# A change to a kernel

A Trainium2 kernel in raw Bass. Each change is traced through the code before it is run; then its result is given, and at the end why.

## The inputs

The reference program's inputs, by name, type and shape:

~~~text
x: float32 [6250, 128]
src: int32 [206250]
dst: int32 [206250]
edge_attr_64: float32 [206250, 64]
edge_weight: float32 [206250]
L0_gnn_Wk: float32 [128, 128]
L0_gnn_bk: float32 [128]
L0_gnn_Wm: float32 [128, 128]
L0_gnn_bm: float32 [128]
L0_gnn_Wq: float32 [128, 128]
L0_gnn_bq: float32 [128]
L0_gnn_W1: float32 [128, 128]
L0_gnn_b1: float32 [128]
L0_gnn_gamma: float32 [128]
L0_gnn_beta: float32 [128]
L0_gnn_W2: float32 [128, 128]
L0_gnn_b2: float32 [128]
L1_gnn_Wq: float32 [128, 128]
L1_gnn_bq: float32 [128]
L1_gnn_Wk: float32 [128, 128]
L1_gnn_bk: float32 [128]
L1_gnn_Wv: float32 [128, 128]
L1_gnn_bv: float32 [128]
L1_gnn_We: float32 [64, 8]
L1_gnn_be: float32 [8]
L1_gnn_Wo: float32 [128, 128]
L1_gnn_bo: float32 [128]
L2_gnn_W: float32 [4, 128, 32]
L2_gnn_a_src: float32 [4, 32, 1]
L2_gnn_a_dst: float32 [4, 32, 1]
L3_gnn_W1: float32 [128, 128]
L3_gnn_b1: float32 [128]
L3_gnn_W2: float32 [128, 128]
L3_gnn_b2: float32 [128]
~~~

## The kernel

This version passes the check below. Parts that the changes do not touch are left out, as marked.

~~~python
from contextlib import ExitStack
import concourse.bass as bass
from concourse import mybir
F32 = mybir.dt.float32
I32 = mybir.dt.int32
I16 = mybir.dt.int16
BF16 = mybir.dt.bfloat16
ALU = mybir.AluOpType
ACT = mybir.ActivationFunctionType
AX = mybir.AxisListType
P = 128
N, D, E = 6250, 128, 206250
EF = 64
BPG = 4
NG = -(-N // (P * BPG))
NB = NG * BPG
NPAD = NB * P
GN = BPG * P
# ... lines 19 to 25 left out
C = 2048
LOGC, LOGP = 11, 7
# ... lines 28 to 32 left out
EPS = 1e-5
class Seq:
    def __init__(self, eng, sem, base=0, i=None, per=0):
        self.eng, self.sem, self.base, self.i, self.per, self.k = eng, sem, base, i, per, 0
    def did(self, ins):
        self.k += 1
        ins.then_inc(self.sem, 1)
    def value(self, k):
        return self.base + k if self.i is None else self.i * self.per + (self.base + k)
    def wait(self):
        self.eng.wait_ge(self.sem, self.value(self.k))
    def do(self, ins):
        self.did(ins)
        self.wait()
def group_seq(eng, sem, g, per):
    return Seq(eng, sem, g * per) if isinstance(g, int) else Seq(eng, sem, 0, g, per)
class Line(Seq):
    def __init__(self, eng, sem, total):
        super().__init__(eng, sem, total[0])
        self.total = total
    def did(self, ins):
        super().did(ins)
        self.total[0] += 1
def graph_layers_kernel(nc, A, out):
    with ExitStack() as ctx:
        def sb(name, shape, dt=F32):
            return ctx.enter_context(nc.sbuf_tensor(name, shape, dt))
        sems = {}
        def S(name):
            if name not in sems:
                sems[name] = ctx.enter_context(nc.semaphore(name))
            return sems[name]
# ... lines 65 to 68 left out
        def line(v):
            return Line(v, S("line_steps"), line_total)
        def dram(name, shape, dt=F32):
            return nc.dram_tensor(name, shape, dt).ap()
        psB = ctx.enter_context(nc.psum_tensor("psB", [P, 4, 512], F32))
        psR = ctx.enter_context(nc.psum_tensor("psR", [P, 4, 512], F32))
        psC = psR[:, 0:2, :].rearrange("p a b -> p (a b)")
        psA = psR[:, 2, :]
        psD = psR[:, 3, :]
        near_ps = psB[:, :, :].rearrange("p a b -> p (a b)")
        sum_ps = psR[:, :, :].rearrange("p a b -> p (a b)")
        HEADS_AT = 136 * (K + 1)
        xsb = sb("xsb", [P, NB, D])
        ident = sb("ident", [P, P])
        ones = sb("ones", [P, P])
# ... lines 84 to 90 stand in the diff
        bcat1 = sb("bcat1", [P, 3 * D])
        w1_0 = sb("w1_0", [P, D])
# ... lines 93 to 125 left out
        WORK = 14900
        work = sb("work", [P, WORK])
        at = [0]
# ... lines 129 to 141 left out
        keyin = [work[:, i * C:(i + 1) * C] for i in range(2)]
# ... lines 143 to 151 left out
        X = region[:, 0:C]
        Y = region[:, C:2 * C]
# ... lines 154 to 161 left out
        part_i = sb("part_i", [P, 8], I32)
# ... lines 163 to 176 left out
        hst = sb("hst", [P, BPG, D])
        hst2 = sb("hst2", [P, BPG, D])
        hT = sb("hT", [P, 2, GN])
        tab = sb("tab", [P, BPG, 3 * D])
        ln_s = sb("ln_s", [P, 4, BPG])
        ln_a = sb("ln_a", [P, 4, NB])
# ... lines 183 to 194 left out
        mcar = sb("mcar", [P, 8])
        dwide = work[:, 0:1024]
# ... lines 197 to 204 stand in the diff
        paya_dram = dram("payload_by_dst", [EP, PW])
        q0_t = dram("q0", [NPAD, D])
        k0_t = dram("k0", [NPAD, D])
        qm0_t = dram("qm0", [NPAD, 264])
        q1_t = dram("q1", [NPAD, D])
        kv1_t = dram("kv1", [NPAD, 2 * D])
# ... lines 211 to 217 left out
        class Pass:
            def __init__(self, name, H, dh, soft, tabs, tabd, near, W):
                self.name, self.H, self.dh, self.soft = name, H, dh, soft
                self.tabs, self.tabd, self.near, self.W = tabs, tabd, near, W
                self.o = 0 if name == "pB" else 1
                self.HF = near.shape[1] if near is not None else D
                self.made = 3 if near is not None else 2
                self.F = H * (dh + 1) if soft else D
                self.ps = dram(f"state_{name}", [EP + 1, W])
# ... lines 227 to 245 left out
        PB = Pass("pB", H0, 0, True, k0_t, q0_t, qxb_t, 12)
        PA = Pass("pA", H0, 32, False, qm0_t, k0_t, qxa_t, D)
        P1 = Pass("p1", H1, 16, True, kv1_t, q1_t, qxa_t, 144)
        P2 = Pass("p2", H2, 32, True, h2_t, ed2_t, edx_t, 136)
        P3 = Pass("p3", 1, D, False, x3_t, None, None, D)
# ... lines 251 to 257 stand in the diff
        P3.steps, P3.needs = 3, [("j3_out", 16 * NG)]
        PB.started = [("spread_out", 16 * NN)]
        PA.started = [("spread_out", 32 * NN)]
# ... lines 261 to 263 left out
        def grows(t, g):
            return t[bass.ds(g * GN, GN), :].rearrange("(j p) w -> p j w", p=P)
        def constants_pool(g):
            g.memset(ident[:, :], 0.0).then_inc(S("c_fill"), 1)
# ... lines 268 to 273 left out
            g.iota(nid_i[:, :], [[P, NB]], base=0, channel_multiplier=1).then_inc(S("consts"), 1)
            g.iota(eid_i, [[1, C]], base=0, channel_multiplier=C).then_inc(S("consts"), 1)
            g.iota(part_i[:, :], [[0, 8]], base=0, channel_multiplier=1).then_inc(S("consts"), 1)
# ... lines 277 to 288 left out
        def zeros_sp(sp):
            n = EP // (4 * P)
            sp.dma_start(qxb_t[0:EP, :].rearrange("(p r c) w -> p r (c w)", p=P, c=4),
                         zero_t[:, :].unsqueeze(1).to_broadcast([P, n, 4 * D])).then_inc(S("zeroed"), 16)
            c = T // 13
            sp.dma_start(edx_t[0:EP, :].rearrange("(p r c) w -> p r (c w)", p=P, c=c),
                         zero_t[:, 0:4 * c].unsqueeze(1).to_broadcast([P, 13, 4 * c])).then_inc(S("zeroed"), 16)
        def zeros_chunk_sp(sp, i):
            c = 2 * K // 2
            sp.dma_start(qxa_t[0:EP, :].rearrange("(p r) w -> p (r w)", p=P)[:, bass.ds(i * (2 * K * D), 2 * K * D)].rearrange("p (r w) -> p r w", w=2 * D),
                         zero_t[:, 0:2 * D].unsqueeze(1).to_broadcast([P, c, 2 * D])).then_inc(S("zeroed_a"), 16)
        def padding_dve(v):
            nc.vector.memset(X.bitcast(I32), PADN).then_inc(S("padded"), 1)
# ... lines 302 to 307 stand in the diff
                nc.vector.memset(nt_c[o][:, 0:1], 0.0).then_inc(S("dummies"), 1)
                nc.vector.memset(nt_i[o][:, :], 0).then_inc(S("dummies"), 1)
            nc.vector.memset(nt_b[:, :], 0.0).then_inc(S("dummies"), 1)
            nc.vector.memset(we2[:, :], 0.0).then_inc(S("dummies"), 1)
            nc.vector.memset(pay0[:, :, :], 0.0).then_inc(S("dummies"), 1)
            nc.vector.memset(attr[:, :, :], 0.0).then_inc(S("dummies"), 1)
            nc.vector.memset(pcol_i[:, :], 0).then_inc(S("dummies"), 1)
            nc.vector.memset(pcol_f[:, :], 0.0).then_inc(S("dummies"), 1)
            nc.vector.memset(rst[:, :, :], -BIG).then_inc(S("dummies"), 1)
            nc.vector.memset(dd[:, :, :], -BIG).then_inc(S("dummies"), 1)
            for o in range(2):
                nc.vector.memset(restart[o][:, :, 0:1], -BIG).then_inc(S("dummies"), 1)
            for b in range(2):
# ... lines 321 to 331 stand in the diff
            def load(dst, src):
                n[0] += 1
                sp.dma_start(dst, src).then_inc(S("loaded"), 16)
            def row(name):
                return A[name].rearrange("(a d) -> a d", a=1)
            sp.wait_ge(S("padded"), 4)
            full, rest = E // C, E % C
            with nc.allow_non_contiguous_dma(reason="the edge after each partition's run"):
                sp.dma_start(next_i[0:full - 1, :], A["dst"][0:full * C].rearrange("(p c) -> p c", c=C)[1:full, 0:1]).then_inc(S("ends_in"), 16)
                sp.dma_start(next_i[full - 1:full, :], A["dst"][full * C:full * C + 1].rearrange("(p c) -> p c", p=1)).then_inc(S("ends_in"), 16)
            for name, dst in (("src", X), ("dst", Y)):
                d = dst.bitcast(I32)
# ... lines 344 to 351 stand in the diff
            for j, nm in enumerate("qkv"):
                load(wcat1[:, j * D:(j + 1) * D], A["L1_gnn_W" + nm])
                load(bcat1[:, j * D:(j + 1) * D], row("L1_gnn_b" + nm).to_broadcast([P, D]))
            load(w1_0[:, :], A["L0_gnn_W1"])
            load(w2_0[:, :], A["L0_gnn_W2"])
            load(b2_0[:, :], row("L0_gnn_b2").to_broadcast([P, D]))
# ... lines 358 to 360 left out
            sp.wait_ge(S("dummies"), DUMMIES)
# ... lines 362 to 365 left out
            load(bo_1[:, :], row("L1_gnn_bo").to_broadcast([P, D]))
            load(w_2[:, 0:D].rearrange("i (h o) -> i h o", h=H2), A["L2_gnn_W"].rearrange("h i o -> i h o"))
            for j, nm in enumerate(("src", "dst")):
                load(avec[:, j, :], A["L2_gnn_a_" + nm].rearrange("(a h) o b -> a (h o b)", a=1).to_broadcast([P, D]))
                load(w3raw[:, j, :], A[f"L3_gnn_W{j + 1}"])
                load(b3[:, j, :], row(f"L3_gnn_b{j + 1}").to_broadcast([P, D]))
# ... lines 372 to 378 stand in the diff
            v.wait_ge(S("consts"), CONSTS)
            q = line(v)
            srcs, dsts = X.bitcast(I32), Y.bitcast(I32)
            kb, ka = keyin[0].bitcast(I32), keyin[1].bitcast(I32)
            q.did(nc.vector.tensor_scalar(kb, srcs, 13, 1 << 30, ALU.logical_shift_left, ALU.bitwise_or))
            q.do(nc.vector.tensor_scalar(ka, dsts, 32.0, None, ALU.add))
# ... lines 385 to 390 stand in the diff
            q.did(nc.vector.tensor_tensor(falls[:, C - 1:C], next_i[:, :], dsts[:, C - 1:C], ALU.is_lt))
            q.wait()
            q.do(nc.vector.tensor_reduce(flag_f[:, 0:1], falls, AX.X, ALU.add))
            v.sem_inc(S("keys_made"), 1)
        def flag_pe(pe):
            pe.wait_ge(S("keys_made"), 2)
            nc.tensor.matmul(psC[:, 0:1], ones[:, :], flag_f[:, 0:1], start=True, stop=True).then_inc(S("falls_sum"), 1)
        def flag_dve(v):
            q = line(v)
            v.wait_ge(S("falls_sum"), 1)
            q.do(nc.vector.tensor_scalar(flag_f[:, 1:2], psC[:, 0:1], 1.0, None, ALU.min))
            q.do(nc.vector.tensor_copy(flag_i[:, :], flag_f[:, 1:2]))
            v.sem_inc(S("flag_made"), 1)
        def unsorted(eng):
            eng.wait_ge(S("flag_made"), 1)
# ... lines 406 to 528 stand in the diff
            before = "j1 j2 j3".split().index(nm)
            return S("proj_" + what), value + before * (NG + (what in ("tr", "ht", "psfree", "tabfree")))
        def norm_group(v, nm, g, q, first_write):
            xg = xsb[:, bass.ds(g * BPG, BPG), :]
            bc = lambda k: ln_s[:, k, :].unsqueeze(2).to_broadcast([P, BPG, D])
# ... lines 534 to 540 left out
            nc.vector.tensor_scalar(ln_s[:, 2, :], ln_s[:, 0, :], 1.0 / D, EPS, ALU.mult, ALU.add).then_inc(S("proj_var"), 1)
# ... lines 542 to 546 left out
        def sqrt_act(act, nm, g):
            act.wait_ge(*proj_on(nm, "var", g + 1))
            nc.scalar.activation(ln_s[:, 3, :], ln_s[:, 2, :], ACT.Sqrt).then_inc(S("proj_sqrt"), 1)
# ... lines 550 to 553 left out
        def take_dve(v, nm, ncol, g):
# ... lines 555 to 561 left out
            v.wait_ge(*proj_on(nm, "tab", g + 1))
# ... lines 563 to 574 left out
        def proj_act(act, nm, g):
            sqrt_act(act, nm, g)
            act.wait_ge(*proj_on(nm, "tr", g + 2))
            nc.scalar.copy(hT[:, 1, :], psA[:, :]).then_inc(S("proj_ht"), 1)
        def proj_sp(sp, nm, tabs):
            sp.sem_inc(S("proj_tabfree"), 1)
            with sp.Fori(0, NG) as g:
                if nm == "j3":
                    sp.wait_ge(S(nm + "_steps"), (g + 1) * E2)
                else:
                    sp.wait_ge(*proj_on(nm, "tab", g + 1))
                for t, a, z in tabs:
                    src = hst if nm == "j3" else tab
                    sp.dma_start(grows(t, g), src[:, :, a:z]).then_inc(S(nm + "_out"), 16)
                sp.wait_ge(S(nm + "_out"), g * (16 * len(tabs)) + 16 * len(tabs))
# ... lines 590 to 662 stand in the diff
            with g_.Fori(0, NG) as g:
                g_.wait_ge(*proj_on(nm, "tab", g + 1))
                g_.sem_inc(S("pool_go"), 1)
                g_.tensor_copy(fe_i[:, :], spos[:, bass.ds(g * BPG, BPG)]).then_inc(S("staged"), 1)
# ... lines 667 to 673 left out
        def order_sp(sp, o):
            def sorted_keys():
                sp.dma_start(raw, sorted_dram[o, 0:EP].bitcast(I32).rearrange("(p t) -> p t", t=T)).then_inc(S("raw_in"), 16)
# ... lines 677 to 687 left out
        def edges_in(sp, what, sem):
            full, rest = E // T, E % T
            for name, dst in what:
                sp.dma_start(dst[0:full, 0:T], A[name][0:full * T].rearrange("(p t) -> p t", t=T)).then_inc(sem, 16)
                sp.dma_start(dst[full:full + 1, 0:rest], A[name][full * T:E].rearrange("(p t) -> p t", p=1)).then_inc(sem, 16)
        PAD_COL, PAD_ROW = E % T, E // T // 32 * 32
        def order_dve(v, o):
# ... lines 695 to 715 left out
            v.sem_inc(S("tables_made"), 1)
            q.did(nc.vector.tensor_scalar(diag2[:, 0, :], ident[:, :], segf[:, 0:1], None, ALU.mult))
            q.do(nc.vector.tensor_scalar(diag2[:, 1, :], ident[:, :], segf[:, T - 1:T], None, ALU.mult))
            v.sem_inc(S("tables_made"), 1)
            v.wait_ge(S("ends_rows"), o + 1)
            q.do(nc.vector.tensor_copy(firstrow[:, :], psC[:, 0:P]))
        def masks_dve(v, o):
# ... lines 723 to 735 left out
            if o == 0:
                q.do(nc.vector.tensor_tensor_scan(cnt[:, :], same, ones[:, 0:1].to_broadcast([P, T]), 0.0, ALU.mult, ALU.add))
            v.sem_inc(S("tables_made"), 1)
        def order_pe(pe, o):
            pe.wait_ge(*table("ends", o))
            nc.tensor.matmul(psC[:, 0:2 * P], ones[:, :], diag2[:, :, :].rearrange("p a b -> p (a b)"), start=True, stop=True).then_inc(S("ends_rows"), 1)
# ... lines 742 to 747 stand in the diff
            q.do(nc.vector.tensor_reduce(nt_q[o][:, :], cmp_n, AX.X, ALU.add))
            q.do(nc.vector.tensor_scalar(nt_q[o][:, :], nt_q[o][:, :], -1.0, 0.0, ALU.add, ALU.max))
            q.do(nc.vector.tensor_copy(nt_i[o][:, 0:NB], nt_q[o][:, :]))
            v.sem_inc(S("tables_made"), 1)
        def node_ends_dve(v, o):
            q = line(v)
            v.wait_ge(S("nt_counted"), (NB, NB + NB2)[o])
# ... lines 755 to 757 left out
            v.sem_inc(S("tables_made"), 1)
# ... lines 759 to 766 left out
            q.do(nc.vector.tensor_tensor(prev, prev, has, ALU.mult))
            q.do(nc.vector.tensor_tensor(spos[:, :], prev, none, ALU.add))
# ... lines 769 to 774 stand in the diff
            base = staged(2 * NG)
            with g_.Fori(0, NG) as g:
                for b in range(2):
                    g_.wait_ge(S(f"nt_counted{b}"), g * 2 + 2)
                    g_.sem_inc(S("pool_go"), 1)
                    g_.tensor_copy(half_i[b][:, :], nt_i[0][:, bass.ds(g * BPG + 2 * b, 2)]).then_inc(S("staged"), 1)
# ... lines 781 to 785 left out
        def count_act(o, n, row):
            nc.scalar.activation(rsign, row, ACT.Sign, scale=-1.0, bias=nt_b[:, bass.ds(n, 1)],
                                 accum_out=nt_c[o][:, bass.ds(n + 1, 1)]).then_inc(S("nt_counted"), 1)
        def nodes_act(act):
            act.wait_ge(*table("parts", 0))
            act.wait_ge(S("dummies"), DUMMIES)
# ... lines 792 to 799 left out
        def nodes_pe(pe, o):
            pe.wait_ge(*table("cum", o))
            if o:
                pe.wait_ge(S("pay_read"), NPAY + 1)
# ... lines 804 to 810 stand in the diff
                sp.wait_ge(*PB.on("laid", IT + 1))
            sp.dma_start(near_all, t.rearrange("(j p) w -> p j w", p=P)).then_inc(S("spread_in"), 16)
        def spread_pool(g_, o, t):
# ... lines 814 to 818 left out
            for j in range(NN):
                g_.indirect_dma_start(t, bass.IndirectOffsetOnAxis(ap=spos[:, j:j + 1], axis=0), near_all[:, j, :], None).then_inc(S("spread_out"), 16)
        def payload_in(sp, c):
# ... lines 822 to 829 left out
            for j, (a, z, k) in enumerate(parts):
# ... lines 831 to 834 left out
                sp.dma_start(attr[a:z, 0:k, :], A["edge_attr_64"][bass.ds(r, n), :].rearrange("(p t) w -> p t w", t=k)).then_inc(done, 16)
                sp.dma_start(pcol_i[a:z, 0:k], A["src"][bass.ds(r, n)].rearrange("(p t) -> p t", t=k)).then_inc(done, 16)
                sp.dma_start(pcol_f[a:z, 0:k], A["edge_weight"][bass.ds(r, n)].rearrange("(p t) -> p t", t=k)).then_inc(done, 16)
        def payload_out(sp, c):
            sp.wait_ge(S("pay_made"), c + 1)
            for t in (pay_dram, paya_dram):
                sp.dma_start(t[bass.ds(c * (P * KE), P * KE), :].rearrange("(p t) w -> p t w", t=KE), pay0[:, :, :]).then_inc(S("pay_out"), 16)
# ... lines 842 to 858 left out
        def payload_turned_act(act, c):
# ... lines 860 to 863 left out
            nc.scalar.copy(pay0[:, :, 0:1].rearrange("p t w -> p (t w)"), pcol_i[:, :]).then_inc(S("pay_cols"), 1)
            nc.scalar.copy(pay0[:, :, 1:2].rearrange("p t w -> p (t w)"), pcol_f[:, :]).then_inc(S("pay_cols"), 1)
            act.wait_ge(S("pay_cols"), c * 2 + 2)
            act.sem_inc(S("attr_free"), 1)
        def payload_made_act(act, c):
            act.wait_ge(S("pay_mm"), c + 1)
            nc.scalar.copy(pay0[:, :, 2:10], sum_ps[:, PAY_AT:PAY_AT + PAY_N].rearrange("p (t w) -> p t w", w=8)).then_inc(S("pay_made"), 1)
            act.wait_ge(S("pay_made"), c + 1)
            act.sem_inc(S("pay_read"), 1)
        def paysort_pool(g_):
            g_.wait_ge(*table("masks", 1))
            g_.wait_ge(S("pay_out"), 32 * NPAY + 32)
            with g_.Fori(0, IT // 2) as i:
                for b in range(2):
# ... lines 878 to 880 left out
                    g_.tensor_copy(ix_s[b][:, :], oth_i[1][:, bass.ds(i * (2 * K) + b * K, K)]).then_inc(S(f"paya_ix{b}"), 1)
# ... lines 882 to 933 left out
        def head_rows(q, at=0):
# ... lines 935 to 944 left out
        def pass_dve(v, q):
# ... lines 946 to 967 left out
                nc.vector.tensor_tensor_scan(near_ps[:, 0:m], near_ps[:, 0:m], zt[:, 0:m], 0.0, ALU.mult, ALU.add).then_inc(q.s("held"), 1)
            def half(i, b, last):
                c = Seq(v, q.s("steps"), q.base("steps") + b * q.steps, i, 2 * q.steps)
                t0 = i * (2 * K) + b * K
# ... lines 972 to 1287 left out
        def stats_dve(v):
            q = PB
            with v.Fori(0, NG) as g:
# ... lines 1291 to 1294 left out
                to = stat[:, bass.ds(g * BPG, BPG), :, :]
# ... lines 1296 to 1450 left out
        def end1_act(act):
            def turned(g):
                act.wait_ge(S("end_tr"), g + 2)
                nc.scalar.copy(hT[:, 0, :], psD[:, :]).then_inc(S("end_at"), 1)
# ... lines 1455 to 1509 left out
        def end3_act(act):
            with act.Fori(0, NG) as g:
                act.wait_ge(S("end_tr"), g + (NG + 2))
                nc.scalar.copy(hT[:, :, :], psB[:, 0:2, :]).then_inc(S("end_at"), 1)
        def end3_sp(sp):
# ... lines 1515 to 1520 left out
            with sp.Fori(0, NG - 1) as g:
                group(g)
                sp.dma_start(grows(out, g), hst2[:, :, :]).then_inc(S("y_out"), 16)
            group(NG - 1)
            r0 = (NG - 1) * GN
            whole, rest = (N - r0) // P, (N - r0) % P
            if whole:
                sp.dma_start(out[r0:r0 + whole * P, :].rearrange("(j p) w -> p j w", p=P), hst2[:, 0:whole, :]).then_inc(S("y_out"), 16)
            sp.dma_start(out[r0 + whole * P:N, :], hst2[0:rest, whole, :]).then_inc(S("y_out"), 16)
            sp.wait_ge(S("y_out"), 16 * NG + 16 * (2 if whole else 1))
        block = ctx.enter_context(nc.Block())
        @block.sync
        def _(sp):
# ... lines 1534 to 1558 left out
        def _(g_):
# ... lines 1560 to 1582 left out
            ends_pool(g_, P3)
        @block.vector
# ... lines 1585 to 1592 stand in the diff
            order_dve(v, 0)
            node_parts_dve(v, 0)
# ... lines 1595 to 1618 left out
            with v.If(unsorted(v) < 1):
# ... lines 1620 to 1623 left out
        @block.scalar
# ... lines 1625 to 1635 stand in the diff
            pass_act(act, PA)
            carry_act(act, PA)
# ... lines 1638 to 1644 left out
            pass_act(act, P3)
            carry_act(act, P3)
# ... lines 1647 to 1654 stand in the diff
                sort_pe(pe, 1)
            order_pe(pe, 0)
# ... lines 1657 to 1688 left out
~~~

## The check

Each version is built for the chip and then run in the instruction-level simulator with its race detector on. The run must end, and the outputs must be finite and agree with the reference within bounds. A version can fail by a data race, a semaphore race, a deadlock, NaN or inf, wrong values, a read of memory that it has not written, or a refusal by the build. The simulator fills memory that was never written with NaN and refuses most reads of bytes that still belong to an earlier tile. The race detector takes semaphore waits and drains, with what follows from them, as order. Queue order serves between TensorE's matmuls and transposes, except in the row-tile case below; on another engine it does not order a compute instruction's write after an earlier compute instruction's read, whatever the distance. It also counts as data races, when nothing orders them, two engines on one PSUM bank and 32-partition quadrant, reads included; two matmuls from different row tiles of one tiling mode into one bank and quadrant; and two Pool instructions in which different Q7 cores both read or both write the same 16 partitions, the cores being counted from each operand's start partition. A wait on an engine's compute instruction covers its earlier compute instructions. Most reads of SBUF or PSUM bytes last written under another tensor's name are refused, padding included.

## Change 1, to the kernel above

~~~diff
--- before.py
+++ after.py
@@ -84,7 +84,8 @@
         before = sb("before", [P, P])
         after = sb("after", [P, P])
         nid = sb("nid", [P, NB])
-        sgn = sb("sgn", [P, 8])
+        sgn = sb("sgn", [P, 2])
+        eps_t = sb("eps_t", [P, 1])
         wcat0 = sb("wcat0", [P, 3 * D])
         bcat0 = sb("bcat0", [P, 3 * D])
         wcat1 = sb("wcat1", [P, 3 * D])
@@ -197,8 +198,8 @@
         wwide = work[:, 1024:2048]
         def ends(q):
             return work[:, 2048:2048 + NB * q.W].rearrange("p (j w) -> p j w", w=q.W)
-        h_all = work[:, 0:NPAD].rearrange("p (j d) -> p j d", d=D)
-        sq_all = work[:, NPAD:2 * NPAD].rearrange("p (j d) -> p j d", d=D)
+        unread = work[:, 3 * C:3 * C + NPAD].rearrange("p (j d) -> p j d", d=D)
+        tab0 = [tab[:, :, :], work[:, 3 * C + NPAD:3 * C + NPAD + BPG * 3 * D].rearrange("p (j w) -> p j w", w=3 * D)]
         keys_dram = dram("keys_in", [2, P, C])
         sorted_dram = dram("keys_sorted", [2, P * C])
         pay_dram = dram("payload", [EP, PW])
@@ -251,7 +252,7 @@
         passes = [PB, PA, P1, P2, P3]
         NN = PADN // P + 1
         SCATTER = 16 * BPG * NG
-        PB.steps, PB.needs = 9, [("tables_made", 8), ("j0_out", 16 * 3 * NG), ("spread_out", 16 * NN)]
+        PB.steps, PB.needs = 9, [("tables_made", 8), ("j0_out0", 48 * (NG + 1 >> 1)), ("j0_out1", 48 * (NG >> 1)), ("spread_out", 16 * NN)]
         PA.steps, PA.needs = 6, [("edges_ready", 1), ("qm_out", 16 * NG), ("spread_out", 32 * NN)]
         P1.steps, P1.needs = 11, [("j1_out", 32 * NG)]
         P2.steps, P2.needs = 11, [("j2_out", 32 * NG)]
@@ -302,6 +303,7 @@
             nc.vector.memset(Y.bitcast(I32), PADN).then_inc(S("padded"), 1)
             nc.vector.memset(xsb[:, N // P:NB, :], 0.0).then_inc(S("padded"), 1)
             nc.vector.memset(next_i[:, :], PADN).then_inc(S("padded"), 1)
+            nc.vector.memset(eps_t[:, :], EPS).then_inc(S("padded"), 1)
             nc.vector.memset(ctz[:, :], 0.0).then_inc(S("dummies"), 1)
             for o in range(2):
                 nc.vector.memset(oth_i[o][:, T:T + 2 * K], 0).then_inc(S("dummies"), 1)
@@ -321,11 +323,11 @@
                 nc.vector.memset(psrow[b], 0.0).then_inc(S("dummies"), 1)
             v.wait_ge(S("consts"), CONSTS)
             q = line(v)
-            for k in range(8):
-                q.did(nc.vector.tensor_scalar(part_i[:, k:k + 1], part_i[:, k:k + 1], k, 1, ALU.logical_shift_right, ALU.bitwise_and))
+            q.did(nc.vector.tensor_scalar(part_i[:, 0:2], part_i[:, 0:2], 1, 0, ALU.bitwise_and, ALU.bitwise_or))
             q.did(nc.vector.tensor_copy(nid[:, :], nid_i[:, :]))
             q.wait()
-            q.do(nc.vector.tensor_scalar(sgn[:, :], part_i[:, :], -2.0, 1.0, ALU.mult, ALU.add))
+            q.did(nc.vector.tensor_scalar(sgn[:, 0:1], part_i[:, 0:1], -2.0, 1.0, ALU.mult, ALU.add))
+            q.do(nc.vector.tensor_scalar(sgn[:, 1:2], part_i[:, 1:2], 2.0, -1.0, ALU.mult, ALU.add))
         DUMMIES = 19
         def loads_sp(sp):
             n = [0]
@@ -344,8 +346,8 @@
                 sp.dma_start(d[0:full, :], A[name][0:full * C].rearrange("(p c) -> p c", c=C)).then_inc(S("ends_in"), 16)
                 sp.dma_start(d[full:full + 1, 0:rest], A[name][full * C:E].rearrange("(p c) -> p c", p=1)).then_inc(S("ends_in"), 16)
             whole = N // P
-            load(xsb[:, 0:whole, :], A["x"][0:whole * P, :].rearrange("(j p) w -> p j w", p=P))
-            load(xsb[0:N - whole * P, whole, :], A["x"][whole * P:N, :])
+            sp.dma_start(xsb[:, 0:whole, :], A["x"][0:whole * P, :].rearrange("(j p) w -> p j w", p=P)).then_inc(S("x_in"), 16)
+            sp.dma_start(xsb[0:N - whole * P, whole, :], A["x"][whole * P:N, :]).then_inc(S("x_in"), 16)
             for j, nm in enumerate("kqm"):
                 load(wcat0[:, j * D:(j + 1) * D], A["L0_gnn_W" + nm])
                 load(bcat0[:, j * D:(j + 1) * D], row("L0_gnn_b" + nm).to_broadcast([P, D]))
@@ -372,7 +374,7 @@
             assert n[0] == NLOADS, n[0]
             for q in passes:
                 sp.dma_start(q.ps[EP:EP + 1, :], ctz[:, 0:q.W]).then_inc(S("dummy_rows"), 16)
-        NLOADS = 2 + 6 + 6 + 3 + 3 + 4 + 2 + 1 + 6
+        NLOADS = 6 + 6 + 3 + 3 + 4 + 2 + 1 + 6
         NDUMMY = 5
         def keys_dve(v):
             v.wait_ge(S("ends_in"), 96)
@@ -385,6 +387,11 @@
             q.did(nc.vector.tensor_tensor(kb, kb, dsts, ALU.bitwise_or))
             q.do(nc.vector.tensor_scalar(ka, ka, 18, 0, ALU.logical_shift_left, ALU.bitwise_or))
             q.did(nc.vector.tensor_tensor(ka, ka, eid_i, ALU.bitwise_or))
+            q.wait()
+            for o in range(2):
+                for h in range(2):
+                    a = keyin[o].rearrange("p (n h) -> p h n", h=2)[:, h]
+                    q.did(nc.vector.tensor_scalar(a, a, sgn[:, h:h + 1], None, ALU.mult))
             q.wait()
             v.sem_inc(S("keys_made"), 1)
             q.did(nc.vector.tensor_tensor(falls[:, 0:C - 1], dsts[:, 1:C], dsts[:, 0:C - 1], ALU.is_lt))
@@ -406,123 +413,135 @@
             return eng.value_load(flag_i[0:1, 0:1], min_val=0, max_val=1)
         def keys_sp(sp):
             sp.wait_ge(S("keys_made"), 1)
-            for o in range(2):
-                sp.dma_start(keys_dram[o], keyin[o]).then_inc(S("keys_out"), 16)
-            sp.wait_ge(S("keys_out"), 32)
-        SORT_STEPS = sum(4 * k for k in range(1, LOGC)) + 2 * LOGC * (LOGP + 1) + sum(4 * q for q in range(1, LOGP)) + 2 * LOGP
-        SORT_TURNS = 2 * LOGP
-        SORT_SIGNS = 2 * LOGP + 1
-        class Sort:
-            def __init__(self):
-                self.cur, self.oth = X, Y
+            sp.dma_start(keys_dram[1], keyin[1]).then_inc(S("keys_out"), 16)
+            sp.wait_ge(S("keys_out"), 16)
+        def part_ops(lp):
+            n = (2 if lp == 0 else 4) + 2 * (LOGC - 2)
+            return (n + 2, n + 4) if lp < LOGP else (n + 2, n + 2)
+        def cross_ops(lp):
+            flip = 4 if lp < LOGP else 2
+            return (flip, 2 * flip) if lp == 1 else (2 * flip + 2 * (lp - 2) + 2, 2 * flip + 2 * (lp - 2) + 4)
+        turn_steps = []
+        SORT_STEPS = sum(4 + 2 * (k - 1) for k in range(1, LOGC))
+        for lp in range(LOGP + 1):
+            if lp:
+                turn_steps.append([SORT_STEPS + n for n in cross_ops(lp)])
+                SORT_STEPS += cross_ops(lp)[1]
+            if lp < LOGP:
+                turn_steps.append([SORT_STEPS + n for n in part_ops(lp)])
+            SORT_STEPS += part_ops(lp)[1]
+        SORT_TURNS = 2 * len(turn_steps)
+        SORTED_AT = Y
+        class Keys:
+            def __init__(self, cur):
+                self.cur, self.oth = cur, Y
+                self.stages = 0
             def swap(self):
-                self.cur, self.oth = self.oth, self.cur
-        def stage_views(a, j, k, directed):
-            s = 1 << j
-            if directed:
-                w = a.rearrange("p (g d n h s) -> p d h g n s", d=2, n=1 << (k - 1 - j), h=2, s=s)
-                return [(w[:, d, 0], w[:, d, 1]) for d in range(2)]
-            w = a.rearrange("p (n h s) -> p h n s", h=2, s=s)
-            return [(w[:, 0], w[:, 1])]
+                self.cur, self.oth = self.oth, (X if self.oth is Y else Y)
+                self.stages += 1
+        def pairs(a, j):
+            w = a.rearrange("p (n h s) -> p h n s", h=2, s=1 << j)
+            return w[:, 0], w[:, 1]
+        def pairs_by_sign(a, j):
+            w = a.rearrange("p (g d h s) -> p d h g s", d=2, h=2, s=1 << j)
+            return [(w[:, d, 0], w[:, d, 1]) for d in range(2)]
+        def turn_half(a, h):
+            return a[:, h * (C // 2):(h + 1) * (C // 2)]
+        def turn_quarters(a, y):
+            return a.rearrange("p (x y n h) -> p y h x n", x=2, y=2, h=2)[:, y]
         def sort_dve(v, o):
             q = Seq(v, S("sort_steps"), o * SORT_STEPS)
-            b = Sort()
-            turn, sign = [0], [0]
-            def stage(j, k, directed):
-                for d, ((lo, hi), (lo2, hi2)) in enumerate(zip(stage_views(b.cur, j, k, directed), stage_views(b.oth, j, k, directed))):
-                    q.did(nc.vector.tensor_tensor(lo2, lo, hi, ALU.max if d else ALU.min))
-                    q.did(nc.vector.tensor_tensor(hi2, lo, hi, ALU.min if d else ALU.max))
+            b = Keys(X if o else keyin[0])
+            turn = [0]
+            def order(to, lo, hi):
+                q.did(nc.vector.tensor_tensor(to[0], lo, hi, ALU.min))
+                q.did(nc.vector.tensor_tensor(to[1], lo, hi, ALU.max))
+            def flip_order(to, held, other):
+                q.did(nc.vector.scalar_tensor_tensor(out=to[0], in0=other, scalar=-1.0, in1=held, op0=ALU.mult, op1=ALU.min))
+                q.did(nc.vector.scalar_tensor_tensor(out=to[1], in0=other, scalar=-1.0, in1=held, op0=ALU.mult, op1=ALU.max))
+            def stage(j):
+                order(pairs(b.oth, j), *pairs(b.cur, j))
                 b.swap()
                 q.wait()
-            def signed():
-                sign[0] += 1
-                v.wait_ge(S("sort_signs"), o * SORT_SIGNS + sign[0])
+            def flip_signed(to, a, j):
+                (t0, t1), ((lo0, hi0), (lo1, hi1)) = pairs_by_sign(to, j), pairs_by_sign(a, j)
+                flip_order(t0, lo0, hi0)
+                flip_order(t1, hi1, lo1)
+            def flip_plain(to, a, j):
+                lo, hi = pairs(a, j)
+                flip_order(pairs(to, j), lo, hi)
+            def turned(h):
+                v.wait_ge(S("sort_turns"), o * SORT_TURNS + 2 * turn[0] + h + 1)
+            def last_by_halves():
+                for h in range(2):
+                    order(pairs(turn_half(b.oth, h), 0), *pairs(turn_half(b.cur, h), 0))
                 b.swap()
-            v.wait_ge(S("sort_in"), o * 16 + 16)
+            if o:
+                v.wait_ge(S("sort_in"), 16)
             for k in range(1, LOGC):
-                for j in reversed(range(k)):
-                    stage(j, k, True)
-            for k in range(LOGC, LOGC + LOGP + 1):
-                if k > LOGC:
-                    signed()
-                    turn[0] += 1
-                    v.wait_ge(S("sort_turns"), o * SORT_TURNS + turn[0])
-                    nc.vector.tensor_copy(b.oth, psB[:, :, :].rearrange("p a b -> p (a b)")).then_inc(S("sort_evacs"), 1)
+                flip_signed(b.oth, b.cur, k - 1)
+                b.swap()
+                q.wait()
+                for j in reversed(range(k - 1)):
+                    stage(j)
+                if k == 5 and not o:
+                    beside_sort_dve(v)
+            flip_plain(b.oth, b.cur, LOGC - 1)
+            b.swap()
+            q.wait()
+            for j in reversed(range(1, LOGC - 1)):
+                stage(j)
+            last_by_halves()
+            for lp in range(1, LOGP + 1):
+                for h in range(2):
+                    turned(h)
+                    (flip_signed if lp < LOGP else flip_plain)(turn_half(b.oth, h), turn_half(sum_ps, h), lp - 1)
+                b.swap()
+                q.wait()
+                for j in reversed(range(1, lp - 1)):
+                    stage(j)
+                if lp > 1:
+                    for y in range(2):
+                        to, a = turn_quarters(b.oth, y), turn_quarters(b.cur, y)
+                        order((to[:, 0], to[:, 1]), a[:, 0], a[:, 1])
                     b.swap()
-                    v.wait_ge(S("sort_evacs"), o * LOGP + turn[0] // 2 + 1)
-                    lp = k - LOGC
-                    for j in reversed(range(lp)):
-                        stage(j, lp, k < LOGC + LOGP)
-                    turn[0] += 1
-                signed()
-                for j in reversed(range(LOGC)):
-                    stage(j, LOGC, False)
+                turn[0] += 1
+                for y in range(2):
+                    turned(1 if lp == 1 else y)
+                    order([turn_quarter(b.oth, 2 * x + y) for x in range(2)], *[turn_quarter(sum_ps, 2 * x + y) for x in range(2)])
+                b.swap()
+                turn[0] += 1
+                q.wait()
+                for j in reversed(range(1, LOGC - 1)):
+                    stage(j)
+                if lp < LOGP:
+                    last_by_halves()
+                else:
+                    stage(0)
             assert q.k == SORT_STEPS, (q.k, SORT_STEPS)
-            assert b.cur is sorted_at(), "the sorted keys' buffer"
-        def sorted_at():
-            n = sum(range(1, LOGC)) + LOGC * (LOGP + 1) + sum(range(1, LOGP + 1)) + SORT_SIGNS + LOGP
-            return Y if n % 2 else X
-        def sort_act(act, o):
-            b = Sort()
-            steps = sum(4 * k for k in range(1, LOGC))
-            for _ in range(sum(range(1, LOGC))):
-                b.swap()
-            turn = 0
-            for k in range(LOGC, LOGC + LOGP + 1):
-                lp = k - LOGC
-                if lp:
-                    act.wait_ge(S("sort_steps"), o * SORT_STEPS + steps)
-                    nc.scalar.mul(b.oth, b.cur, sgn[:, lp - 1:lp]).then_inc(S("sort_signs"), 1)
-                    b.swap()
-                    b.swap()
-                    steps += (4 if lp < LOGP else 2) * lp
-                    for _ in range(lp):
-                        b.swap()
-                    turn += 2
-                    act.wait_ge(S("sort_turns"), o * SORT_TURNS + turn)
-                    nc.scalar.mul(b.oth, psB[:, :, :].rearrange("p a b -> p (a b)"),
-                                  sgn[:, lp:lp + 1]).then_inc(S("sort_signs"), 1)
-                else:
-                    act.wait_ge(S("sort_steps"), o * SORT_STEPS + steps)
-                    nc.scalar.mul(b.oth, b.cur, sgn[:, 0:1]).then_inc(S("sort_signs"), 1)
-                b.swap()
-                steps += 2 * LOGC
-                for _ in range(LOGC):
-                    b.swap()
+            assert b.cur is SORTED_AT
+        def turn_quarter(a, y):
+            return a[:, y * (C // 4):(y + 1) * (C // 4)]
         def sort_pe(pe, o):
-            b = Sort()
-            steps = sum(4 * k for k in range(1, LOGC)) + 2 * LOGC
-            for _ in range(sum(range(1, LOGC)) + 1 + LOGC):
-                b.swap()
-            def turn_all():
-                for c in range(C // P):
-                    ins = nc.tensor.transpose(psB[:, c // 4, (c % 4) * P:(c % 4 + 1) * P], b.cur[:, c * P:(c + 1) * P], ident[:, :])
-                ins.then_inc(S("sort_turns"), 1)
-            sign = 1
-            for lp in range(1, LOGP + 1):
-                b.swap()
-                sign += 1
-                pe.wait_ge(S("sort_signs"), o * SORT_SIGNS + sign)
-                turn_all()
-                b.swap()
-                for _ in range(lp):
-                    b.swap()
-                steps += (4 if lp < LOGP else 2) * lp
-                pe.wait_ge(S("sort_evacs"), o * LOGP + lp)
-                pe.wait_ge(S("sort_steps"), o * SORT_STEPS + steps)
-                turn_all()
-                b.swap()
-                sign += 1
-                steps += 2 * LOGC
-                for _ in range(LOGC):
-                    b.swap()
+            n = sum(range(1, LOGC + 1))
+            for turn, steps in enumerate(turn_steps):
+                back, lp = turn % 2, turn // 2 + 1
+                n += 0 if turn == 0 else lp if back else LOGC
+                keys = Y if n % 2 else X
+                for h in range(2):
+                    pe.wait_ge(S("sort_steps"), o * SORT_STEPS + steps[h])
+                    for c in range(C // P):
+                        if (c // 4 % 2 if back and lp > 1 else c // 8) == h:
+                            ins = nc.tensor.transpose(sum_ps[:, c * P:(c + 1) * P], keys[:, c * P:(c + 1) * P], ident[:, :])
+                    ins.then_inc(S("sort_turns"), 1)
         def sort_sp(sp, o):
-            sp.dma_start(X, keys_dram[o]).then_inc(S("sort_in"), 16)
-            if o == 0:
+            if o:
+                sp.dma_start(X, keys_dram[1]).then_inc(S("sort_in"), 16)
+            else:
                 proj0_sp(sp)
                 zeros_sp(sp)
             sp.wait_ge(S("sort_steps"), (o + 1) * SORT_STEPS)
-            sp.dma_start(sorted_dram[o, :].rearrange("(p c) -> p c", c=C), sorted_at()).then_inc(S("sort_out"), 16)
+            sp.dma_start(sorted_dram[o, :].rearrange("(p c) -> p c", c=C), SORTED_AT).then_inc(S("sort_out"), 16)
             sp.wait_ge(S("sort_out"), o * 16 + 16)
         LN_STEPS = 9
         def proj_on(nm, what, value):
@@ -590,73 +609,76 @@
                 if nm in SCATTERED:
                     sp.wait_ge(S("scat_out"), g * (16 * BPG) + (SCATTERED.index(nm) * SCATTER + 16 * BPG))
                 sp.sem_inc(S("proj_tabfree"), 1)
-        def proj0_dve(v):
+        def beside_sort_dve(v):
+            flag_dve(v)
+            q = line(v)
+            v.wait_ge(S("sqrt0"), 1)
+            q.do(nc.vector.reciprocal(ln_a[:, 2, :], ln_a[:, 3, :]))
+            q.do(nc.vector.tensor_tensor(ln_a[:, 0, :], ln_a[:, 1, :], ln_a[:, 2, :], ALU.mult))
+            v.sem_inc(S("ln0_by_dve"), 1)
             v.wait_ge(S("loaded"), 16 * NLOADS)
-            v.wait_ge(S("keys_out"), 32)
-            q = line(v)
-            bc = lambda k: ln_a[:, k, :].unsqueeze(2).to_broadcast([P, NB, D])
-            q.do(nc.vector.tensor_reduce(ln_a[:, 0, :], xsb[:, :, :], AX.X, ALU.add))
-            q.do(nc.vector.tensor_scalar(ln_a[:, 1, :], ln_a[:, 0, :], -1.0 / D, None, ALU.mult))
-            q.do(nc.vector.tensor_tensor(h_all, xsb[:, :, :], bc(1), ALU.add))
-            q.do(nc.vector.tensor_tensor(sq_all, h_all, h_all, ALU.mult))
-            q.do(nc.vector.tensor_reduce(ln_a[:, 0, :], sq_all, AX.X, ALU.add))
-            q.do(nc.vector.tensor_scalar(ln_a[:, 2, :], ln_a[:, 0, :], 1.0 / D, EPS, ALU.mult, ALU.add))
-            v.sem_inc(S("ln0_by_dve"), 1)
             for j in range(2):
                 q.do(nc.vector.tensor_tensor(hst2[:, 0, :], w_2[:, 0:D], avec[:, j, :], ALU.mult))
                 q.do(nc.vector.tensor_reduce(w_2[:, D + 4 * j:D + 4 * j + 4], hst2[:, 0, :].rearrange("p (h o) -> p h o", h=H2), AX.X, ALU.add))
-            v.wait_ge(S("sqrt0"), 1)
-            q.do(nc.vector.reciprocal(ln_a[:, 1, :], ln_a[:, 3, :]))
-            q.do(nc.vector.tensor_tensor(h_all, h_all, bc(1), ALU.mult))
-            q.do(nc.vector.tensor_scalar(h_all, h_all, 0.0, None, ALU.max))
-            v.sem_inc(S("ln0_by_dve"), 1)
+        def norm0_act(act):
+            act.wait_ge(S("x_in"), 32)
+            for j in range(NB):
+                nc.scalar.activation(unread[:, j, :], xsb[:, j, :], ACT.Identity, accum_out=ln_a[:, 0, j:j + 1]).then_inc(S("ln0_sums"), 1)
+            act.wait_ge(S("ln0_sums"), NB)
+            nc.scalar.mul(ln_a[:, 1, :], ln_a[:, 0, :], -1.0 / D).then_inc(S("ln0_mean"), 1)
+            act.wait_ge(S("ln0_mean"), 1)
+            for j in range(NB):
+                nc.scalar.activation(unread[:, j, :], xsb[:, j, :], ACT.Square, bias=ln_a[:, 1, j:j + 1],
+                                     accum_out=ln_a[:, 2, j:j + 1]).then_inc(S("ln0_sums"), 1)
+            act.wait_ge(S("ln0_sums"), 2 * NB)
+            nc.scalar.activation(ln_a[:, 3, :], ln_a[:, 2, :], ACT.Sqrt, scale=1.0 / D, bias=eps_t[:, 0:1]).then_inc(S("sqrt0"), 1)
         def proj0_act(act):
-            act.wait_ge(S("loaded"), 16 * NLOADS)
             nc.scalar.mul(wcat0[:, D:2 * D], wcat0[:, D:2 * D], 1.0 / (32 ** 0.5)).then_inc(S("w0_scaled"), 1)
             nc.scalar.mul(bcat0[:, D:2 * D], bcat0[:, D:2 * D], 1.0 / (32 ** 0.5)).then_inc(S("w0_scaled"), 1)
             act.wait_ge(S("ln0_by_dve"), 1)
-            nc.scalar.activation(ln_a[:, 3, :], ln_a[:, 2, :], ACT.Sqrt).then_inc(S("sqrt0"), 1)
-            act.wait_ge(S("ln0_by_dve"), 2)
-            def turned(g):
+            def normed(g):
+                for j in range(BPG):
+                    n = g * BPG + j
+                    ins = nc.scalar.activation(hst[:, j, :], xsb[:, n, :], ACT.Relu, scale=ln_a[:, 2, n:n + 1], bias=ln_a[:, 0, n:n + 1])
+                ins.then_inc(S("h0_group"), 1)
+            normed(0)
+            for g in range(NG):
                 act.wait_ge(S("tr0"), g + 1)
-                nc.scalar.copy(hT[:, 0, :], psA[:, :]).then_inc(S("ht0"), 1)
-            def take(g):
+                nc.scalar.copy(hT[:, 0, :].rearrange("p (j d) -> p j d", d=D), psB[:, :, 3 * D:4 * D]).then_inc(S("ht0"), 1)
+                if g < NG - 1:
+                    normed(g + 1)
                 act.wait_ge(S("mm0"), g + 1)
-                act.wait_ge(S("tab0_free"), g + 1)
-                nc.scalar.copy(tab[:, :, :], psB[:, :, 0:3 * D]).then_inc(S("raw0"), 1)
-            act.sem_inc(S("raw0"), 1)
-            nc.scalar.copy(hst[:, :, :], h_all[:, 0:BPG, :]).then_inc(S("h0_group"), 1)
-            with act.Fori(0, NG - 1) as g:
-                turned(g)
-                nc.scalar.copy(hst[:, :, :], h_all[:, bass.ds((g + 1) * BPG, BPG), :]).then_inc(S("h0_group"), 1)
-                take(g)
-            turned(NG - 1)
-            take(NG - 1)
+                if g > 1:
+                    act.wait_ge(S(f"j0_out{g % 2}"), 48 * (g // 2))
+                nc.scalar.copy(tab0[g % 2], psB[:, :, 0:3 * D]).then_inc(S("raw0"), 1)
         def proj0_pe(pe):
             pe.wait_ge(S("w0_scaled"), 2)
-            with pe.Fori(0, NG) as g:
+            for g in range(NG):
                 pe.wait_ge(S("h0_group"), g + 1)
                 for j in range(BPG):
-                    ins = nc.tensor.transpose(psA[:, j * P:(j + 1) * P], hst[:, j, :], ident[:, :])
+                    ins = nc.tensor.transpose(psB[:, j, 3 * D:4 * D], hst[:, j, :], ident[:, :])
                 ins.then_inc(S("tr0"), 1)
                 pe.wait_ge(S("ht0"), g + 1)
-                pe.wait_ge(S("raw0"), g + 1)
+                if g:
+                    pe.wait_ge(S("raw0"), g)
                 for j in range(BPG):
                     ins = nc.tensor.matmul(psB[:, j, 0:3 * D], hT[:, 0, j * P:(j + 1) * P], wcat0[:, :], start=True, stop=True)
                 ins.then_inc(S("mm0"), 1)
         def proj0_pool(g_):
-            with g_.Fori(0, NG) as g:
-                g_.wait_ge(S("raw0"), g + 2)
-                g_.tensor_tensor(tab[:, :, :], tab[:, :, :], bcat0[:, :].unsqueeze(1).to_broadcast([P, BPG, 3 * D]), ALU.add).then_inc(S("tab0"), 1)
+            for g in range(NG):
+                t = tab0[g % 2]
+                g_.wait_ge(S("raw0"), g + 1)
+                g_.tensor_tensor(t, t, bcat0[:, :].unsqueeze(1).to_broadcast([P, BPG, 3 * D]), ALU.add).then_inc(S("tab0"), 1)
         def proj0_sp(sp):
-            sp.sem_inc(S("tab0_free"), 1)
-            with sp.Fori(0, NG) as g:
+            for g in range(NG):
+                t, out0 = tab0[g % 2], S(f"j0_out{g % 2}")
                 sp.wait_ge(S("tab0"), g + 1)
-                sp.dma_start(grows(k0_t, g), tab[:, :, 0:D]).then_inc(S("j0_out"), 16)
-                sp.dma_start(grows(q0_t, g), tab[:, :, D:2 * D]).then_inc(S("j0_out"), 16)
-                sp.dma_start(grows(qm0_t, g)[:, :, 0:2 * D], tab[:, :, D:3 * D]).then_inc(S("j0_out"), 16)
-                sp.wait_ge(S("j0_out"), g * 48 + 48)
-                sp.sem_inc(S("tab0_free"), 1)
+                sp.dma_start(grows(k0_t, g), t[:, :, 0:D]).then_inc(out0, 16)
+                sp.dma_start(grows(q0_t, g), t[:, :, D:2 * D]).then_inc(out0, 16)
+                sp.dma_start(grows(qm0_t, g)[:, :, 0:2 * D], t[:, :, D:3 * D]).then_inc(out0, 16)
+        def proj0_wait(eng):
+            for b in range(2):
+                eng.wait_ge(S(f"j0_out{b}"), 48 * ((NG + 1 - b) // 2))
         SCATTERED = ["j1", "j2"]
         def scatter_pool(g_, nm, a, z, t):
             base = staged(NG)
@@ -742,6 +764,7 @@
         def node_parts_dve(v, o):
             q = line(v)
             if o == 0:
+                proj0_wait(v)
                 q.did(nc.vector.tensor_scalar(nt_b[:, 0:NB], nid[:, :], 0.5, None, ALU.add))
             q.do(nc.vector.tensor_tensor(cmp_n, firstrow[:, :].unsqueeze(1).to_broadcast([P, NB, P]),
                                          nid[:, :].unsqueeze(2).to_broadcast([P, NB, P]), ALU.is_le))
@@ -769,6 +792,7 @@
             v.sem_inc(S("nodes_ready"), 1)
         def nodes_pool(g_):
             g_.wait_ge(S("keyrow_out"), 16)
+            g_.wait_ge(S("keys_out"), 16)
             g_.wait_ge(*table("parts", 0))
             g_.sem_inc(S("nt_counted0"), 2)
             g_.sem_inc(S("nt_counted1"), 2)
@@ -804,7 +828,7 @@
             nc.tensor.matmul(psD[:, 0:NB], down1[:, :], nt_c[o][:, 1:NB + 1], start=True, stop=False)
             nc.tensor.matmul(psD[:, 0:NB], wrap1[:, :], nt_c[o][:, 0:NB], start=False, stop=True).then_inc(S("nt_prev"), 1)
         def spread_sp(sp, o, t):
-            sp.wait_ge(S("j0_out"), 16 * 3 * NG)
+            proj0_wait(sp)
             sp.wait_ge(*table("masks", 1))
             sp.wait_ge(S("keyrow_out"), 32)
             if o:
@@ -1585,8 +1609,6 @@
         def _(v):
             padding_dve(v)
             keys_dve(v)
-            flag_dve(v)
-            proj0_dve(v)
             sort_dve(v, 0)
             with v.If(unsorted(v) > 0):
                 sort_dve(v, 1)
@@ -1625,11 +1647,9 @@
         def _(act):
             act.sem_inc(S("attr_free"), 1)
             act.sem_inc(S("pay_read"), 1)
+            norm0_act(act)
             weights3_act(act)
             proj0_act(act)
-            sort_act(act, 0)
-            with act.If(unsorted(act) > 0):
-                sort_act(act, 1)
             nodes_act(act)
             pass_act(act, PB)
             carry_act(act, PB)
@@ -1647,8 +1667,8 @@
             end3_act(act)
         @block.tensor
         def _(pe):
+            flag_pe(pe)
             weights3_pe(pe)
-            flag_pe(pe)
             proj0_pe(pe)
             sort_pe(pe, 0)
             with pe.If(unsorted(pe) > 0):
~~~

### Trace

1. The hunks in order.
- 84: `sgn` shrinks to [P, 2]; new `eps_t` [P, 1].
- 197: `h_all` and `sq_all` go; `unread` is work[6144:12800], and `tab0` is `tab` plus work[12800:14336].
- 251: `PB.needs` uses `j0_out0` and `j0_out1`.
- 302: `eps_t` gets a memset with a `padded` increment.
- 321: `part_i` and `sgn` are reduced to two columns of alternating sign.
- 344 and 372: the `xsb` loads move to `x_in`; `NLOADS` drops by 2.
- 385: the keys are multiplied by `sgn` in `keyin`.
- 406: the sort is rewritten without ACT; its turns go through `sum_ps` (psR), DVE reads PSUM directly, and only `keyin[1]` goes to DRAM.
- 590: the first layer's norm moves to ACT; proj0 is unrolled, with transposes now in psB columns 384:512.
- 742, 769, 804: new waits on `j0_out*` and `keys_out`.
- 1585, 1625, 1647: calls are removed, added or reordered.

2. Space and regions. NG = 13, NB = 52, NPAD = 6656 and C = 2048. `unread` ends at 6144 + 6656 = 12800. `tab0[1]` ends at 12800 + 1536 = 14336, below WORK = 14900. Both clear `keyin`, which ends at 4096. The places of `eid_i` and `falls` are left out, so overlap with them stays open.

3. `eps_t`. Who writes it before the Sqrt, and what orders that? The writer is `nc.vector.memset(eps_t[:, :], EPS).then_inc(S("padded"), 1)`. The memsets before it in the same function increment `padded` for X, Y, `xsb` and `next_i`, so `eps_t` is increment number 5. The sync queue still has `sp.wait_ge(S("padded"), 4)`, which the first four satisfy.

The reader is `nc.scalar.activation(ln_a[:, 3, :], ln_a[:, 2, :], ACT.Sqrt, scale=1.0 / D, bias=eps_t[:, 0:1])`. Its path is `x_in` at 32, `ln0_sums` at 52, `ln0_mean` at 1 and `ln0_sums` at 104. Only `x_in` comes from another engine's chain, and it reaches back to `padded` at 4. ACT's two starting `sem_inc` calls wait for nothing. The 104 activations make the memset finish long before in time, but no wait orders it. This is a write and a read of `eps_t` with no order: a data race on the printed lines.

4. The other parts of `norm0_act`. `xsb` is fully covered: its memset is `padded` number 3 and both loads give `x_in` 32. The second pass rewrites `unread` after `ln0_sums` reaches NB, and `ln_a[:, 0]` and `ln_a[:, 2]` are waited on before use. The values hold: mean is the sum times -1/D, the squares are of x + (-mean), and Sqrt applies 1/D and EPS. DVE then makes 1/std in column 2 and -mean/std in column 0, and Relu with that scale and bias is the normed row. DVE overwrites columns 0 and 2 only after `sqrt0`.

5. proj0 and its PSUM banks. Each psB row j is one bank: [P, 4, 512] in F32 is 2 KiB per row. Matmuls fill columns 0:384 of bank j, and transposes fill 384:512 of the same bank. Can ACT read a bank while PE writes it?

For g = 0, ACT runs `normed(0)` (`h0_group` = 1), waits `tr0` 1, copies to `hT` (`ht0` = 1), then issues `normed(1)`, whose last activation sets `h0_group` = 2. Only then does it wait `mm0` 1 and issue `nc.scalar.copy(tab0[g % 2], psB[:, :, 0:3 * D])`, whose completion sets `raw0` = 1.

PE at g = 0 transposes, waits `ht0` 1 and issues four matmuls, the last setting `mm0` = 1. At g = 1 it waits `h0_group` 2, already given, and issues `nc.tensor.transpose(psB[:, j, 3 * D:4 * D], hst[:, j, :], ident[:, :])`. The wait `pe.wait_ge(S("raw0"), g)` stands after these transposes, before the matmuls.

So the transposes of group 1 and ACT's copy of group 0 both follow `mm0` 1, and nothing orders one against the other. They use all four psB banks and all quadrants. The Trainium skill's PSUM page says that TensorE writing and ScalarE reading one bank and quadrant collide even at disjoint columns. The check counts that as a data race.

The middle trip g = 6 is the same: `h0_group` 7 was given before ACT waits `mm0` 6 for its copy of group 5. At g = 12 the transposes race with the copy of group 11. Trips 1 to 12 all show it. From ACT's g = 2 on, the `j0_out` wait delays ACT's copy further, and still nothing holds PE's transposes.

6. The remaining proj0 pairs. `hst` is rewritten for g + 1 after `tr0` g + 1, so after its read. `hT` is rewritten after `tr0` g + 2, which PE gives after the matmuls of g, in program order. `tab0[g % 2]` is reused at g = 2 after `j0_out0` reaches 48: right. The totals 48 * 7 and 48 * 6 agree with 13 groups.

7. The sort's buffers and banks. The first exchange reads `keyin[0]` and writes Y; the next writes X. DVE waits its `falls` reduction before Y is overwritten. The sort's transposes go to psR while proj0 uses psB, so those two keep apart. Forward turns send half h to banks 2h and 2h + 1; backward turns with lp > 1 send banks h and h + 2, matching `turn_quarter(sum_ps, 2 * x + y)`. PE on the other half works on other banks.

8. DVE operands from PSUM. `flip_order` on `turn_half(sum_ps, h)` and `order` on two quarters of `sum_ps` each take both tensor inputs from PSUM. The Trainium skill states that VectorE may take at most one tensor input from PSUM, that a second is read as zeros, and that no error is reported. On the chip the exchanges would then compare with zero. Whether the builder refuses it, or the simulator models it, is not shown. It comes later in the run than proj0's first groups can, though a builder's refusal would come before any run.

9. `flag_pe` now precedes `weights3_pe`, and `flag_dve` reads `psC` later, at k = 5. The banks of `weights3_pe` are left out, so nothing is concluded there. `nodes_pool` gains a `keys_out` wait at 16, which `keys_sp` supplies.

10. Weighing. Two accesses lack order on printed lines alone: the Sqrt's read of `eps_t`, behind a `padded` wait still at 4, and the transposes of group g + 1 against ACT's copy of group g in the same psB banks. The first is met earliest and the second recurs in every group. The two-PSUM-input exchanges are a further fault that would show as wrong values or a refusal. The forecast is a data race, with a build refusal as the main alternative.

Verdict before the run: it fails with a data race (chance of passing: 4 in 100).

### Result

The version was refused by the build.

~~~text
AssertionError: scalar_tensor_tensor: in0 and in1 cannot both be in PSUM; an instruction reads at most one non-scalar input from PSUM (copy one to SBUF first)
  line 1612, in _: sort_dve(v, 0)
  line 498, in sort_dve: (flip_signed if lp < LOGP else flip_plain)(turn_half(b.oth, h), turn_half(sum_ps, h), lp - 1)
  line 468, in flip_signed: flip_order(t0, lo0, hi0)
  line 460, in flip_order: q.did(nc.vector.scalar_tensor_tensor(out=to[0], in0=other, scalar=-1.0, in1=held, op0=ALU.mult, op1=ALU.min))
~~~

## Trying a fix

Step 8 found it: at line 498 `flip_signed` hands `flip_order` (line 460) `in0` and `in1` from `sum_ps`; the back turn's `order` repeats the slip. One operand needs SBUF; turned parts of `b.cur` are free for it. Steps 3 and 5 name two races, also mended.

~~~diff
--- before.py
+++ after.py
@@ -337,5 +337,5 @@
             def row(name):
                 return A[name].rearrange("(a d) -> a d", a=1)
-            sp.wait_ge(S("padded"), 4)
+            sp.wait_ge(S("padded"), 5)
             full, rest = E // C, E % C
             with nc.allow_non_contiguous_dma(reason="the edge after each partition's run"):
@@ -473,4 +473,8 @@
             def turned(h):
                 v.wait_ge(S("sort_turns"), o * SORT_TURNS + 2 * turn[0] + h + 1)
+            def evacuated(to, a, h):
+                nc.vector.tensor_copy(to, a).then_inc(S("sort_evacs"), 1)
+                v.wait_ge(S("sort_evacs"), o * SORT_TURNS + 2 * turn[0] + h + 1)
+                return to
             def last_by_halves():
                 for h in range(2):
@@ -496,5 +500,5 @@
                 for h in range(2):
                     turned(h)
-                    (flip_signed if lp < LOGP else flip_plain)(turn_half(b.oth, h), turn_half(sum_ps, h), lp - 1)
+                    (flip_signed if lp < LOGP else flip_plain)(turn_half(b.oth, h), evacuated(turn_half(b.cur, h), turn_half(sum_ps, h), h), lp - 1)
                 b.swap()
                 q.wait()
@@ -509,5 +513,6 @@
                 for y in range(2):
                     turned(1 if lp == 1 else y)
-                    order([turn_quarter(b.oth, 2 * x + y) for x in range(2)], *[turn_quarter(sum_ps, 2 * x + y) for x in range(2)])
+                    order([turn_quarter(b.oth, 2 * x + y) for x in range(2)],
+                          evacuated(turn_quarter(b.cur, y), turn_quarter(sum_ps, y), y), turn_quarter(sum_ps, 2 + y))
                 b.swap()
                 turn[0] += 1
@@ -656,10 +661,10 @@
             for g in range(NG):
                 pe.wait_ge(S("h0_group"), g + 1)
+                if g:
+                    pe.wait_ge(S("raw0"), g)
                 for j in range(BPG):
                     ins = nc.tensor.transpose(psB[:, j, 3 * D:4 * D], hst[:, j, :], ident[:, :])
                 ins.then_inc(S("tr0"), 1)
                 pe.wait_ge(S("ht0"), g + 1)
-                if g:
-                    pe.wait_ge(S("raw0"), g)
                 for j in range(BPG):
                     ins = nc.tensor.matmul(psB[:, j, 0:3 * D], hT[:, 0, j * P:(j + 1) * P], wcat0[:, :], start=True, stop=True)
~~~

Each exchange now has at most one PSUM input. Copies have their own semaphore, two per turn, 28 per sort, so `SORT_STEPS` and `turn_steps` stand. Each copy follows `turned` and lands on keys already transposed. The `raw0` wait before the transposes closes no cycle, since ACT issues `normed(g + 1)` and its copy without them; `padded` at 5 orders `eps_t`. Risks left: the banks of `weights3_pe`, the places of `falls` and `eid_i`, and left-out waits. Chance of passing: 62 in 100.

The patched version failed with a data race.

~~~text
RaceCondition: Single-core race (core 0)
WRITE(work) without proper synchronization with prior op WRITE(work) which is DVE instruction #23, but this WRITE is only synchronized with DVE instructions through #5.
Prior Instruction I-2850 : DVE Memset out=[dt.float32@work_set+5712:[[14900, 128], [1, 1872]]] mode=Const constant=0  update:S[dummies]++1
Current Instruction I-6155 : ACT Activation wait:S[x_in]>=32 out=[dt.float32@work_set+6144:[[14900, 128], [1, 128]], dt.float32@ln_a_set:[[208, 128], [1, 1]]] in=[dt.float32@xsb_set:[[6656, 128], [1, 128]], 0, 1, 0] func=ActivationFunctionType.Identity  update:S[ln0_sums]++1
~~~

### A second try, on top of the first

The build now passes: the first fault is gone, and this race, which it hid, shows. The ACT write goes to `work` at 6144, the first row of `unread`. The DVE write is a memset of columns 5712 to 7583 with `dummies`, DVE instruction 23. Five `padded` memsets come first, so it is the 18th `dummies` one of 19, by that count likely `psrow[0]`. ACT knows DVE only through 5, by `x_in` and the mended `padded` wait. The change set it off by moving the norm to ACT: `h_all` and `sq_all` lay over these columns but were written by DVE after its memsets. A repair must order every `dummies` memset before the first `unread` write; waiting in `norm0_act` serves all 104 writes and the later `tab0[1]`.

~~~diff
--- before.py
+++ after.py
@@ -627,4 +627,5 @@
                 q.do(nc.vector.tensor_reduce(w_2[:, D + 4 * j:D + 4 * j + 4], hst2[:, 0, :].rearrange("p (h o) -> p h o", h=H2), AX.X, ALU.add))
         def norm0_act(act):
+            act.wait_ge(S("dummies"), DUMMIES)
             act.wait_ge(S("x_in"), 32)
             for j in range(NB):
~~~

`DUMMIES` is 19, the full count, and DVE issues those memsets before it waits for `consts`, so ACT's wait closes no cycle and orders both `psrow` memsets. Overwriting their zeros is no new step: the old `h_all` and `sq_all` covered columns 0 to 13311, and the new values are finite. Still open are `falls` and `eid_i`, whose places are left out, the banks of `weights3_pe`, and the sort's later turns, which the run has not been shown to reach. Chance of passing: 64 in 100.

The patched version passed the check.

The pass bears out the missing order on `dummies` and cures the fault; the patched version was not run on a chip. Only the `dummies` memsets on bytes that ACT writes had to come first, not every one; the one shown is the 18th of 19 and the place of the 19th is left out, so the full count is the safe wait. That wait also covers the `eps_t` memset, so `padded` at 5 is spare. No run tested the `raw0` hunk alone; it gives up transposes beside ACT's `tab0` copy, which `psA`, used before the change, would keep. The flips no longer read PSUM directly.

## Why change 1 failed

The deciding rule is the Trainium skill's PSUM limit, one tensor input from PSUM for a VectorE instruction, which the builder enforces. Before the change `tensor_copy` and ACT's `mul` brought each turned array into SBUF, so the exchanges read SBUF only. The second rule: writes of the same bytes by two engines need a wait between them; before, DVE wrote both the memsets and the norm's arrays there, with its own waits between.

On a chip. The build refuses this version, so no program exists and nothing reaches a chip.

The trace in hindsight. Step 8 found the refused operands and cited the page's limit, then left "Whether the builder refuses it" open, and step 10 ranked two races above it. Yet the check lists a refusal by the build among the failures, and it comes before any instruction runs, as step 8 itself noted. Both inputs stand on the printed lines without any condition. The builder's assertion was not printed beforehand; the rule it enforces was.

The two races of steps 3 and 5 follow from the code, but no run showed them, since both were mended in the first try. The patched version has neither: the `padded` and `dummies` waits order `eps_t`, and the `raw0` wait stands before the transposes.

Step 4 checked `unread` only against ACT's own second pass. The memset that raced with it showed only in the run, as the place of `psrow` in `work` is left out. Still, `unread` had passed to a new writer in a shared buffer, and its order after DVE's memsets was worth listing as open. The same step's "mean is the sum times -1/D" has the sign wrong: that product is the negated mean, and the rest of the step uses it as such.

To carry over. When a change drops a copy out of PSUM and lets VectorE read the turned data directly, list the memory of both tensor inputs of each exchange. Two in PSUM break a stated limit, and a build refusal then ranks above any race. When work on a shared buffer moves to another engine, list the old engine's earlier reads and writes there and find the wait that orders each before the new engine's writes.
